# A change to a kernel

A Trainium2 kernel in raw Bass. Each change is traced through the code before it is run; then its result is given, and at the end why.

## The inputs

From the reference program:

~~~python
kernel_name = 'mk_macaron_d1_jaxref_r4_c60d41'
~~~

The reference program's inputs, by name, type and shape:

~~~text
L0_attn_x: float32 [16, 512, 256]
L0_attn_Wq: float32 [256, 256]
L0_attn_bq: float32 [256]
L0_attn_Wk: float32 [256, 256]
L0_attn_bk: float32 [256]
L0_attn_Wv: float32 [256, 256]
L0_attn_bv: float32 [256]
L0_attn_W0: float32 [256, 256]
L0_attn_b0: float32 [256]
L0_ffn_W_base: float32 [256, 256]
L0_ffn_b_base: float32 [256]
L0_ffn_W_enc: float32 [8, 256, 64]
L0_ffn_b_enc: float32 [8, 64]
L0_ffn_W_dec: float32 [8, 64, 256]
L0_ffn_b_dec: float32 [8, 256]
L0_ffn_W_down: float32 [8, 256, 64]
L0_ffn_b_down: float32 [8, 64]
L0_ffn_W_up: float32 [8, 64, 256]
L0_ffn_b_up: float32 [8, 256]
L0_ffn_connected_idx: int32 [8]
~~~

## The kernel

This version passes the check below. Parts that the changes do not touch are left out, as marked.

~~~python
from contextlib import ExitStack
import numpy as np
# ... lines 3 to 8 stand in the diff
ACT = mybir.ActivationFunctionType
AX = mybir.AxisListType
B, S, D = 16, 512, 256
H, HD = 16, 16
N, R = 8, 64
T = S // 128
C = D // 128
G = H // 4
NP = N // 2
# ... lines 18 to 23 left out
GT = D + 1 + R
CONST = dict(ident=128, half=N, less=N, cos=C * S, sin=C * S)
def constants():
    inv = (np.float32(1.0) / np.float32(10000.0) ** (np.arange(0, D, 2, dtype=np.float32) / np.float32(D)))
    ang = np.arange(S, dtype=np.float32)[:, None] * inv.astype(np.float32)[None, :]
    d = np.arange(D)
    cos = np.cos(ang)[:, d // 2].T.reshape(C, 128, S)
    sin = (np.sin(ang)[:, d // 2].T * np.where(d % 2, 1.0, -1.0)[:, None]).reshape(C, 128, S)
    n = np.arange(N)
    half = (np.arange(128)[:, None] // R == n[None, :] % 2)
    rows = [np.eye(128), half, np.tile(n - N, (128, 1)), *cos, *sin]
    return np.concatenate([r.astype(np.float32) for r in rows], axis=1)
class Batch:
    def __init__(self, number, odd):
        self.number, self.odd = number, odd % 2
    def __add__(self, d):
        return Batch(self.number + d, self.odd + d)
    def __sub__(self, d):
        return self + (-d)
def final(b):
# ... lines 44 to 49 stand in the diff
    def at(self, b, event):
        value = (b.number * self.per + event + 1) * self.unit
        return self.sem, max(value, 0) if isinstance(value, int) else value
QK = (("qk", 0, (15, 1)), ("ro1", 0, (16, 0)), ("ro2", 0, (17, 0)), ("ro3", 0, (18, 0)),
      ("ro1", 1, (17, 0)), ("ro2", 1, (18, 1)), ("ro3", 1, (19, 1)),
      ("qk", 2, (19, 0)), ("ro1", 2, (19, 1)), ("ro2", 2, (20, 1)), ("ro3", 2, (21, 1)),
      ("qk", 3, (20, 0)), ("ro1", 3, (20, 1)), ("ro2", 3, (22, 0)), ("ro3", 3, (23, 0)))
def schedule(do, i, now, old, new, load):
    p, n = i - 1, i + 1
    def step(name, *args):
        if name in do:
            do[name](*args)
    def dense(s, half):
        at = (s, half)
        if new and at == (16, 0): step("qk", n, 1)
        if now and half == 0 and s in (4, 8, 12, 16): step("mt", i, s // 4 - 1)
# ... lines 66 to 73 stand in the diff
            if at == (10, 0): step("zs", p, 1)
            for k, when in ((0, (13, 0)), (1, (14, 0)), (2, (16, 1)), (3, (17, 0))):
                if at == when:
                    step("gr", p, 1, k, 0)
                    step("gr", p, 1, k, 1)
            if at == (18, 0):
                step("cost", p, 1)
                step("pick", p, 1)
            if at == (21, 0): step("dn", p, 1)
        if new:
            if at == (0, 0): step("en", n, 0, 0)
            if at == (0, 1): step("en", n, 0, 1)
            if at == (1, 1): step("en", n, 0, 2)
            if at == (2, 0): step("en", n, 0, 3)
            if at == (2, 0): step("zs", n, 0)
            if at == (2, 1): step("gr", n, 0, 0, 0)
            if at == (3, 0): step("gr", n, 0, 0, 1)
            if at == (3, 1): step("gr", n, 0, 1, 0)
            if at == (4, 0):
                step("gr", n, 0, 1, 1)
# ... lines 94 to 101 stand in the diff
            if at == (11, 0): step("up", n, 0, 0)
            if at == (11, 1): step("st", n, 2, 0)
            if at == (12, 0): step("up", n, 0, 1)
            if at == (12, 1):
                step("st", n, 2, 1)
                step("rs", n, 2)
            if at == (13, 1):
                step("lx", n, 2, 0)
                step("lx", n, 2, 1)
            if at == (15, 0):
                step("tr", n, 2, 0)
                step("tr", n, 2, 1)
# ... lines 114 to 116 left out
        if old:
            if at == (1, 0): step("op", p, 1)
            if at == (1, 0): step("st", p, 1, 0)
            if at == (1, 1):
                step("st", p, 1, 1)
                step("rs", p, 1)
            if at == (3, 1): step("lx", p, 1, 0)
            if at == (4, 0): step("lx", p, 1, 1)
# ... lines 125 to 131 left out
        if old:
            if at == (22, 0): step("up", p, 1, 0)
            if at == (22, 1):
                step("up", p, 1, 1)
                step("store", p)
        if load:
            if at == (12, 1): step("load", i + 2)
            if at == (17, 0): step("st", i + 2, 0, 0)
            if at == (17, 1):
                step("st", i + 2, 0, 1)
                step("rs", i + 2, 0)
            if at == (18, 1):
                step("lx", i + 2, 0, 0)
                step("lx", i + 2, 0, 1)
        if at == (23, 0) and new:
            step("va", n, 0)
            step("va", n, 1)
        if at == (23, 1):
            if now: step("ot", i)
# ... lines 151 to 156 stand in the diff
                if 5 <= s < 21: step("s2", i, s - 5, half)
                if s < 16: step("s1", i, s, half)
                if s in (3, 7, 11, 15) and half: step("ms", i, s // 4)
                if 6 <= s < 22 and half == (s < 21): step("pv", i, s - 6)
            dense(s, half)
# ... lines 162 to 168 stand in the diff
    def one(i, number, odd):
        schedule(do, Batch(number, odd), now=0 <= i < B, old=1 <= i <= B, new=i + 1 < B, load=i + 2 < B)
    def known(i):
        one(i, i, i)
    for i in (-1, 0, 1):
        known(i)
    trips = (B - 4) // 2
# ... lines 176 to 178 left out
    for i in range(2 + 2 * trips, B + 1):
        known(i)
def macaron(nc, x_in, Wq, bq, Wk, bk, Wv, bv, W0, b0, W_base, b_base, W_enc, b_enc, W_dec, b_dec, W_down, b_down,
            W_up, b_up, connected_idx, const, out):
    with ExitStack() as ctx:
        def sb(name, shape, dt=F32):
            return ctx.enter_context(nc.sbuf_tensor(name, shape, dt))
        def sem(name):
# ... lines 187 to 194 stand in the diff
        bqk = sb("bqk", [128, 2, C])
        bd_t = sb("bd_t", [R, N])
        bd_sum = sb("bd_sum", [128, N])
        bdec = sb("bdec", [128, C, N])
        bv_bc, b0_bc = sb("bv_bc", [128, D]), sb("b0_bc", [128, D])
        be3 = sb("be3", [3, N * R], BF16)
        ones3 = sb("ones3", [3, 128], BF16)
        ones = sb("ones", [128, 128])
        cst = sb("cst", [128, sum(CONST.values())])
        ident_b = sb("ident_b", [128, 128], BF16)
        cidx = sb("cidx", [128, N])
        power = sb("power", [128, T, 1])
        ofs, v = 0, {}
        for name, width in CONST.items():
            v[name] = cst[:, ofs:ofs + width]
            ofs += width
        ident = v["ident"]
        xin = sb("xin", [128, T, D])
        x1 = [sb(f"x1_{o}", [128, T, D]) for o in range(2)]
# ... lines 214 to 222 stand in the diff
        loss = [sb(f"loss{f}", [128, N]) for f in range(2)]
        tiny = [sb(f"tiny{f}", [128, 4]) for f in range(2)]
# ... lines 225 to 234 stand in the diff
        stack = [[sb(f"stack{o}{a}", [KB + 2, H, S], BF16) for a in range(2)] for o in range(2)]
        va = sb("va", [128, T, H, 32])
        mx = sb("mx", [128, 2, 4 * T])
# ... lines 238 to 247 stand in the diff
        bank1, bank2, bank_o = ps[:, 0:2, :], ps[:, 2:4, :], ps[:, 4, :]
        late, early = ps[:, 5, :], [ps[:, 6, :], ps[:, 7, :]]
        def dense_bank(b, f, x):
            return late if f == 1 and not final(b) else early[x % 2]
        op_full = sig("op_full", 2)
        tr_full = [sig(f"tr_full{s}", C) for s in range(3)]
        en_full = [sig(f"en_full{f}", T) for f in range(2)]
        gr_full = [sig(f"gr_full{f}", NP) for f in range(2)]
# ... lines 256 to 260 left out
        mt_full = sig("mt_full", G)
        nt_full = sig("nt_full", T)
        ot_full = sig("ot_full", C)
        x_loaded = sig("x_loaded", 1, 16)
        stored = sig("stored", 1, 16)
        st_done = [sig(f"st_done{s}", T) for s in range(3)]
        mv_done = [sig(f"mv_done{s}", T) for s in range(3)]
# ... lines 268 to 273 stand in the diff
        z_step = [sig(f"z_step{f}", 5) for f in range(2)]
# ... lines 275 to 281 stand in the diff
        qb_done = sig("qb_done", 4)
        sh_done = sig("sh_done", 4)
        cos_done = sig("cos_done", 4)
        sin_done = sig("sin_done", 4)
        rope_done = sig("rope_done", 4)
        hi_done = sig("hi_done", 4)
        rest_done = sig("rest_done", 4)
        mi_done = sig("mi_done", 4)
        lo_done = sig("lo_done", 4)
# ... lines 291 to 303 left out
        rz_done = sig("rz_done", T)
        on_done = sig("on_done", T)
        oT_done = sig("oT_done", C)
        x2_done = sig("x2_done", 2)
        passed = sem("passed")
        s_first = sem("s_first")
        s_rest = sem("s_rest")
# ... lines 311 to 316 stand in the diff
        s_dec = sem("s_dec")
        s_ready = sem("s_ready")
        FIRST_LOADS, REST_LOADS = 8, 18
        block = ctx.enter_context(nc.Block())
        @block.sync
        def _(sp):
            x_view = x_in.rearrange("b (t p) d -> b p t d", p=128)
            o_view = out.rearrange("b (t p) d -> b p t d", p=128)
            def load(b):
                sp.wait_ge(*up_done[0].at(b - 1, 1))
                sp.dma_start(xin[:], x_view[b.number]).then_inc(x_loaded.sem, 16)
            def bring(signal, dst, src):
                sp.dma_start(dst, src).then_inc(signal, 16)
            enter(dict(load=load))
            with nc.allow_non_contiguous_dma(reason="small bias columns, once"):
                tables = CONST["ident"] + CONST["half"] + CONST["less"]
                bring(s_first, cst[:, 0:tables], const[:, 0:tables])
                bring(s_first, x1[0][0:1, 0:2, :],
                      b_enc.rearrange("(o a) r -> o a r", o=1).rearrange("o (a b) r -> o a (b r)", a=2))
# ... lines 336 to 342 stand in the diff
                for c in range(C):
                    bring(s_rest, wd_all[:, c], W_down[:, 128 * c:128 * c + 128, :].rearrange("n p r -> p n r"))
                    bring(s_rest, bqk[:, 0, c:c + 1], bq[128 * c:128 * c + 128].unsqueeze(1))
                    bring(s_rest, bqk[:, 1, c:c + 1], bk[128 * c:128 * c + 128].unsqueeze(1))
                bring(s_rest, wu_all[0:R], W_up.rearrange("n r d -> r n d"))
# ... lines 348 to 354 stand in the diff
                    bring(s_rest, w[:], a.rearrange("(c p) n -> p c n", p=128))
                bring(s_rest, bv_bc[:], bv.partition_broadcast(128))
                bring(s_rest, b0_bc[:], b0.partition_broadcast(128))
            def store(b):
                sp.wait_ge(*up_done[1].at(b, 1))
                sp.dma_start(o_view[b.number], x2[:]).then_inc(stored.sem, 16)
            def maxima(b, g):
# ... lines 362 to 365 left out
            def stack_up(b, k):
                sp.wait_ge(*lo_done.at(b, k))
# ... lines 368 to 370 left out
                for j, part in enumerate((Q_PARTS, K_PARTS)[k % 2]):
                    sp.dma_start(stack[b.odd][k % 2][HD * j:HD * j + HD, 8 * (k // 2):8 * (k // 2) + 8, :],
                                 scratch[b.odd][k][:, :, part, :].rearrange("h d n -> d h n")).then_inc(stacked[k].sem, 16)
            walk(sp, dict(load=load, store=store, mt=maxima, ro3=stack_up))
            sp.wait_ge(*stored.at(Batch(B - 1, 1), 0))
        @block.tensor
        def _(pe):
            def s1(b, hd, half):
# ... lines 379 to 393 left out
            def pv(b, n):
# ... lines 395 to 400 left out
                for a in range(4):
                    last = pe.matmul(bank_o[32 * a:32 * a + 32, :], va[:, t, 4 * g + a, :], pr[:, n % 2, a, :],
                                     start=(t == 0), stop=(t == T - 1))
                last.then_inc(pv_done.sem, 1)
            def maxima(b, g):
# ... lines 406 to 408 left out
                elif g == 1:
                    pe.wait_ge(*h_done[1].at(b - 1, 1))
                elif g == 2:
                    pe.wait_ge(*h_done[1].at(b - 1, T - 1))
                else:
                    pe.wait_ge(*r_done[1].at(b - 1, 1))
                pe.wait_ge(*mxl_done.at(b, g))
                pe.transpose(bank[0:32, 0:64].bitcast(BF16), mx2[:, g % 2, :, :].rearrange("p a b -> p (a b)"),
                             ident_b[:]).then_inc(mt_full.sem, 1)
            def transposed(b, s, c):
                bank = dense_bank(b, s, c)
                pe.wait_ge(*xn_done[s].at(b, T - 1))
                if s == 0:
                    pe.wait_ge(*va_done.at(b - 1, c))
# ... lines 423 to 428 stand in the diff
            def encode(b, f, t):
# ... lines 430 to 435 stand in the diff
                if f and t == 2 and not final(b):
# ... lines 437 to 444 stand in the diff
                late_f = f and not final(b)
                if part == 1:
                    pass
                elif p == 0:
                    pe.wait_ge(*h_done[f].at(b, T - 1))
                elif late_f or p >= 2:
                    pe.wait_ge(*r_done[f].at(b, p - (1 if late_f else 2)))
# ... lines 452 to 461 stand in the diff
                    last.then_inc(gr_full[f].sem, 1)
            def cost(b, f):
                bank = dense_bank(b, f, 0)
                pe.wait_ge(*z_step[f].at(b, 4))
                pe.wait_ge(*zm_done[f].at(b, 0))
                pe.matmul(bank[:, 0:N], ones[:], zt[f][:, 0, :], start=True, stop=False)
                pe.matmul(bank[:, 0:N], ones[:], z[f][:], start=False, stop=True).then_inc(cost_full[f].sem, 1)
            def down(b, f):
# ... lines 470 to 479 stand in the diff
                if half == 1:
                    pe.wait_ge(*(up_done[1].at(b, 0) if f and not final(b) else mid_done[f].at(b, 0)))
                elif f:
                    pe.wait_ge(*mid_done[1].at(b, 0))
# ... lines 484 to 493 stand in the diff
                if k == 0:
                    pe.wait_ge(*xT_done[2].at(b, C - 1))
                elif k >= 2:
# ... lines 497 to 503 stand in the diff
                pe.wait_ge(*qb_done.at(b, 2 + half))
# ... lines 505 to 511 stand in the diff
                bank = early[t % 2]
                if t >= 2:
                    pe.wait_ge(*on_done.at(b, t - 2))
                elif not final(b):
                    pe.wait_ge(*qb_done.at(b + 1, 2 + t))
                if t == 0:
                    pe.wait_ge(*raw_done.at(b, G - 1))
                for g in range(G):
                    last = pe.transpose(bank[:, 128 * g:128 * g + 128], raw[:, g, 128 * t:128 * t + 128], ident)
                last.then_inc(nt_full.sem, 1)
            def out_transposed(b):
                for c in range(C):
                    bank = early[c]
# ... lines 525 to 527 left out
                    for t in range(T):
                        last = pe.transpose(bank[:, 128 * t:128 * t + 128], on[:, t, 128 * c:128 * c + 128], ident)
                    last.then_inc(ot_full.sem, 1)
            def out_project(b, half):
                bank = late
                pe.wait_ge(*(x2_done.at(b, 0) if half else up_done[1].at(b - 1, 1)))
                if half == 0:
                    pe.wait_ge(*oT_done.at(b, C - 1))
                for t in range(2 * half, 2 * half + 2):
                    for c in range(C):
                        last = pe.matmul(bank[:, D * (t % 2):D * (t % 2) + D], oT[:, c, 128 * t:128 * t + 128],
                                         w_0[:, c, :], start=(c == 0), stop=(c == C - 1))
                last.then_inc(op_full.sem, 1)
# ... lines 541 to 547 stand in the diff
            last.then_inc(s_wt, 1)
            enter(do)
# ... lines 550 to 562 stand in the diff
            act.wait_ge(s_parts, 1)
            for n in range(3):
                act.dma_start(be3[n:n + 1, :], parts[0][0:1, n, :]).then_inc(s_row, 16)
            def s2(b, n, half):
                if half == 0:
                    act.wait_ge(*pv_done.at(b, n - 2))
                for a in range(2 * half, 2 * half + 2):
                    act.wait_ge(*s2_full.at(b, 4 * n + a))
                    act.activation(pr[:, n % 2, a, :], bank2[:, a % 2, :], ACT.Exp, scale=SCALE).then_inc(ex_done.sem, 1)
            def pv(b, n):
                g, t = divmod(n, T)
                if t == T - 1:
# ... lines 575 to 577 left out
                    act.copy(raw[:, g, :], bank_o).then_inc(raw_done.sem, 1)
            def maxima(b, g):
                bank = late
                act.wait_ge(*mt_full.at(b, g))
                act.wait_ge(*mq_done[g % 2].at(b, g // 2 - 1))
                act.copy(mT[:, g % 2, :], bank[0:32, 0:64].bitcast(BF16)).then_inc(mT_done.sem, 1)
            def transposed(b, s, c):
                if s < 2:
# ... lines 586 to 615 stand in the diff
                   .then_inc(qb_done.sem, 1)
            def high(b, k):
                act.wait_ge(*(put_done[k - 2].at(b, 0) if k >= 2 else put_done[k + 2].at(b - 1, 0)))
                act.wait_ge(*rope_done.at(b, k))
                act.copy(parts[k % 2][:, 0, :], qb[k % 2][:]).then_inc(hi_done.sem, 1)
            def middle(b, k):
                act.wait_ge(*rest_done.at(b, k))
                act.copy(parts[k % 2][:, 1, :], qb[k % 2][:]).then_inc(mi_done.sem, 1)
            def out_transposed(b):
                for c in range(C):
# ... lines 626 to 628 left out
                    act.copy(oT[:, c, :], early[c]).then_inc(oT_done.sem, 1)
            do = dict(s2=s2, pv=pv, mt=maxima, tr=transposed, en=encode, dn=down, qk=project,
                           ro2=high, ro3=middle, ot=out_transposed)
            enter(do)
            walk(act, do)
        @block.vector
        def _(dve):
            steps = [0]
            def link(ins):
                steps[0] += 1
                ins.then_inc(s_v, 1)
                dve.wait_ge(s_v, steps[0])
            def s1(b, hd, half):
# ... lines 642 to 645 left out
            def split_maxima(b, g):
# ... lines 647 to 650 left out
                dve.tensor_tensor(mx2[:, g % 2, 1, :], mx[:, g % 2, :], mx2[:, g % 2, 0, :], ALU.subtract)\
                   .then_inc(mxl_done.sem, 1)
            def statistics(b, s, half):
                src = (xin, x2, x1[b.odd])[s]
                dve.wait_ge(*(x_loaded.at(b, 0), x2_done.at(b, half), up_done[0].at(b, half))[s])
                for t in range(2 * half, 2 * half + 2):
                    dve.bn_stats(stats[s][:, t, :], src[:, t, :]).then_inc(st_done[s].sem, 1)
                for t in range(2 * half, 2 * half + 2):
                    dve.wait_ge(*st_done[s].at(b, t))
                    dve.sem_inc(passed, 1)
                    dve.bn_aggr(mv[s][:, t, :], stats[s][:, t, :]).then_inc(mv_done[s].sem, 1)
            def normalise(b, s, half):
                src = (xin, x2, x1[b.odd])[s]
                if half == 0:
                    if s == 2:
                        dve.wait_ge(*oT_done.at(b - 2, C - 1))
                    dve.wait_ge(*rs_done[s].at(b, 0))
# ... lines 668 to 673 stand in the diff
                if p == 0:
                    dve.wait_ge(*zm_done[f].at(b - 1, 0))
                bank = dense_bank(b, f, p)
                dve.wait_ge(*gr_full[f].at(b, p))
                dve.tensor_tensor_reduce(bank[:, 0:GT], bank[:, 0:GT], gram_w[:, p, :], 1.0, 0.0, ALU.mult, ALU.add,
                                         r[f][:, p:p + 1]).then_inc(r_done[f].sem, 1)
                if p == NP - 1:
                    dve.wait_ge(*r_done[f].at(b, NP - 1))
                    dve.tensor_tensor(z[f][:].rearrange("p (a e) -> p a e", e=2), r[f][:].unsqueeze(2).to_broadcast([128, NP, 2]),
                                      v["half"].rearrange("p (a e) -> p a e", e=2), ALU.mult).then_inc(zm_done[f].sem, 1)
            def cost(b, f):
                bank = dense_bank(b, f, 0)
                dve.wait_ge(*cost_full[f].at(b, 0))
                dve.tensor_copy(loss[f][:], bank[:, 0:N]).then_inc(loss_done[f].sem, 1)
            def choose(b, f):
                step, t = pick[f], tiny[f]
# ... lines 690 to 703 left out
            def up(b, f, half):
                bank = dense_bank(b, f, half)
# ... lines 706 to 708 left out
                dve.scalar_tensor_tensor(out=dst[:, q, :], in0=bank.rearrange("p (t d) -> p t d", d=D), scalar=0.5,
                                         in1=src[:, q, :], op0=ALU.mult, op1=ALU.add).then_inc(up_done[f].sem, 1)
            def values(b, half):
                if half == 0:
                    dve.wait_ge(*pv_done.at(b - 1, G * T - 1))
                bank = early[half]
                dve.wait_ge(*va_full.at(b, half))
                dve.tensor_tensor(va[:, 2 * half:2 * half + 2, :, 0:HD], bank.rearrange("p (t h d) -> p t h d", t=2, d=HD),
                                  bv_bc[:].rearrange("p (h d) -> p h d", d=HD).unsqueeze(1).to_broadcast([128, 2, H, HD]),
                                  ALU.add).then_inc(va_done.sem, 1)
            def swap(b, k):
                dve.wait_ge(*qb_done.at(b, k))
                dve.sem_inc(passed, 1)
                dve.stream_shuffle(qs[k % 2][:], qb[k % 2][:], [e ^ 1 for e in range(32)]).then_inc(sh_done.sem, 1)
                dve.wait_ge(*sh_done.at(b, k))
                dve.tensor_tensor(qs[k % 2][:], qs[k % 2][:], v["sin"][:, S * (k // 2):S * (k // 2) + S], ALU.mult).then_inc(sin_done.sem, 1)
            def low(b, k):
                dve.wait_ge(*mi_done.at(b, k))
                dve.tensor_tensor(parts[k % 2][:, 2, :], qb[k % 2][:], parts[k % 2][:, 1, :], ALU.subtract)\
                   .then_inc(lo_done.sem, 1)
            def natural(b, t):
# ... lines 730 to 732 left out
                rows = early[t % 2].rearrange("p (h e) -> p h e", e=32)
# ... lines 734 to 737 left out
            def out_project(b, half):
                if half == 0:
                    dve.wait_ge(*stored.at(b - 1, 0))
                    dve.wait_ge(*b0_done.at(b, 0))
                bank = late
                dve.wait_ge(*op_full.at(b, half))
# ... lines 744 to 750 stand in the diff
            link(dve.memset(ones[:], 1.0))
            link(dve.memset(ones3[:], 1.0))
# ... lines 753 to 759 stand in the diff
            link(dve.tensor_copy(parts[0][0:1, 1, :], be_rest))
# ... lines 761 to 774 stand in the diff
            link(dve.tensor_scalar(cidx[:], z[0][:], 0.0, float(N - 1), ALU.max, ALU.min))
            link(dve.tensor_scalar(gram_w[:, :, 0:D], w_dec, -2.0, None, ALU.mult))
            dve.wait_ge(s_wt, 2)
            for p in range(NP):
                for e in range(2):
                    q = slice(R * e, R * e + R)
                    dve.tensor_scalar(gram_w[q, p, D:D + 1], ps[q, 3, 10 * p + e:10 * p + e + 1], -1.0, None, ALU.mult)
                    dve.tensor_copy(gram_w[q, p, D + 1:GT], ps[q, 2, 128 * p + R * e:128 * p + R * e + R])
# ... lines 783 to 788 stand in the diff
        @block.gpsimd
        def _(pool):
            def deviations(b, s):
                pool.wait_ge(*mv_done[s].at(b, T - 1))
                pool.sem_inc(passed, 1)
                pool.tensor_scalar(rs[s][:], mv[s][:, :, 1:2], EPS, None, ALU.add).then_inc(eps_done[s].sem, 1)
                pool.wait_ge(*eps_done[s].at(b, 0))
                pool.tensor_tensor(rs[s][:], rs[s][:], power[:], ALU.pow).then_inc(rs_done[s].sem, 1)
            def bias_x1(b):
                pool.wait_ge(*xn_done[2].at(b, T - 1))
                x = x1[b.odd]
                pool.tensor_tensor(x[:], x[:], b0_bc[:].unsqueeze(1).to_broadcast([128, T, D]), ALU.add)\
                    .then_inc(b0_done.sem, 1)
            def rotate(b, k):
                q = qb[k % 2]
                pool.wait_ge(*sh_done.at(b, k))
                pool.tensor_tensor(q[:], q[:], v["cos"][:, S * (k // 2):S * (k // 2) + S], ALU.mult).then_inc(cos_done.sem, 1)
                pool.wait_ge(*cos_done.at(b, k))
                pool.wait_ge(*sin_done.at(b, k))
                pool.tensor_tensor(q[:], q[:], qs[k % 2][:], ALU.add).then_inc(rope_done.sem, 1)
            def rest(b, k):
                q = qb[k % 2]
                pool.wait_ge(*hi_done.at(b, k))
                pool.tensor_tensor(q[:], q[:], parts[k % 2][:, 0, :], ALU.subtract).then_inc(rest_done.sem, 1)
            def offsets(b, f):
                zs = z_step[f]
                pool.wait_ge(*loss_done[f].at(b - 1, 0))
                pool.wait_ge(*xT_done[f].at(b, C - 1))
                for c in range(C):
                    pool.sem_inc(passed, 1)
                    pool.tensor_scalar(zt[f][:, c, :], bdec[:, c, :], sx[f][:, c:c + 1], None, ALU.mult).then_inc(zs.sem, 1)
# ... lines 820 to 823 left out
                pool.wait_ge(*zs.at(b, 3))
                pool.sem_inc(passed, 1)
                pool.tensor_scalar(zt[f][:, 0, :], zt[f][:, 0, :], sxx[f][:, 0:1], sxx[f][:, 1:2], ALU.add, ALU.add)\
                    .then_inc(zs.sem, 1)
            def choose(b, f):
                if initial(b):
# ... lines 830 to 852 stand in the diff
        "L0_attn_b0", "L0_ffn_W_base", "L0_ffn_b_base", "L0_ffn_W_enc", "L0_ffn_b_enc", "L0_ffn_W_dec", "L0_ffn_b_dec",
        "L0_ffn_W_down", "L0_ffn_b_down", "L0_ffn_W_up", "L0_ffn_b_up", "L0_ffn_connected_idx"]
def kernel(**inputs):
    import concourse.bacc as bacc
    from concourse.bass_utils import run_bass_kernel_spmd
    nc = bacc.Bacc("TRN2", target_bir_lowering=False, num_devices=1, dynamic_dma_scratch_size=1024)
# ... lines 859 to 863 left out
    args.append(nc.dram_tensor("out_0_dram", (B, S, D), F32, kind="ExternalOutput").ap())
# ... lines 865 to 867 left out
~~~

## The check

Each version is built for the chip and then run in the instruction-level simulator with its race detector on. The run must end, and the outputs must be finite and agree with the reference within bounds. A version can fail by a data race, a semaphore race, a deadlock, NaN or inf, wrong values, a read of memory that it has not written, or a refusal by the build. The simulator fills memory that was never written with NaN and refuses most reads of bytes that still belong to an earlier tile.

## Change 1, to the kernel above

~~~diff
--- before.py
+++ after.py
@@ -3,6 +3,7 @@
 import concourse.bass as bass
 from concourse import mybir
 F32 = mybir.dt.float32
+FR = mybir.dt.float32r
 BF16 = mybir.dt.bfloat16
 I32 = mybir.dt.int32
 ALU = mybir.AluOpType
@@ -44,6 +45,8 @@
     return isinstance(b.number, int) and b.number == B - 1
 def initial(b):
     return isinstance(b.number, int) and b.number == 0
+def at_most_last(b):
+    return Batch(B - 1, B - 1) if isinstance(b.number, int) and b.number > B - 1 else b
 class Signal:
     def __init__(self, sem, per, unit=1):
         self.sem, self.per, self.unit = sem, per, unit
@@ -66,8 +69,10 @@
         if old:
             if at == (0, 0): step("op", p, 0)
             if at == (5, 0): step("tr", p, 1, 0)
+            if at == (5, 1): step("tl", p, 1, 0)
             if at == (5, 1): step("tr", p, 1, 1)
-            if at == (6, 0): step("en", p, 1, 0)
+            if at == (6, 0): step("tl", p, 1, 1)
+            if at == (6, 1): step("en", p, 1, 0)
             if at == (7, 0): step("en", p, 1, 1)
             if at == (8, 1): step("en", p, 1, 2)
             if at == (9, 0): step("en", p, 1, 3)
@@ -94,8 +99,8 @@
                 step("gr", n, 0, 2, 0)
             if at == (4, 1): step("gr", n, 0, 2, 1)
             if at == (5, 0): step("gr", n, 0, 3, 0)
-            if at == (5, 1): step("gr", n, 0, 3, 1)
-            if at == (6, 1):
+            if at == (6, 0): step("gr", n, 0, 3, 1)
+            if at == (7, 0):
                 step("cost", n, 0)
                 step("pick", n, 0)
             if at == (10, 0): step("dn", n, 0)
@@ -151,6 +156,8 @@
             if load:
                 step("tr", i + 2, 0, 0)
                 step("tr", i + 2, 0, 1)
+                step("tl", i + 2, 0, 0)
+                step("tl", i + 2, 0, 1)
     for s in range(24):
         for half in (0, 1):
             if now:
@@ -162,7 +169,7 @@
 def enter(do):
     first = Batch(0, 0)
     for name, args in (("load", ()), ("st", (0, 0)), ("st", (0, 1)), ("rs", (0,)), ("lx", (0, 0)), ("lx", (0, 1)),
-                       ("tr", (0, 0)), ("tr", (0, 1))):
+                       ("tr", (0, 0)), ("tr", (0, 1)), ("tl", (0, 0)), ("tl", (0, 1))):
         if name in do:
             do[name](first, *args)
 def walk(engine, do):
@@ -187,8 +194,9 @@
             return ctx.enter_context(nc.semaphore(name))
         def sig(name, per, unit=1):
             return Signal(sem(name), per, unit)
-        w_q, w_k, w_v, w_0, w_b = (sb(n, [128, C, D]) for n in ("w_q", "w_k", "w_v", "w_0", "w_b"))
-        w_e = sb("w_e", [128, C, N, R])
+        w_q, w_k, w_v, w_0 = (sb(n, [128, C, D]) for n in ("w_q", "w_k", "w_v", "w_0"))
+        w_eh, w_el = (sb(n, [128, C, N, R], FR) for n in ("w_eh", "w_el"))
+        w_bh, w_bl = (sb(n, [128, C, D], FR) for n in ("w_bh", "w_bl"))
         wd_all = sb("wd_all", [128, C, N, R])
         wu_all = sb("wu_all", [R + 1, N, D])
         gram_w = sb("gram_w", [128, NP, GT])
@@ -214,9 +222,10 @@
         x2 = sb("x2", [128, T, D])
         xn = [sb(f"xn{s}", [128, T, D + 1 if s < 2 else D]) for s in range(2)]
         xn.append(sb("xn2", [128, T, D]))
-        xT = [sb(f"xT{s}", [128, C, S]) for s in range(3)]
+        xh, xl = ([sb(f"{n}{f}", [128, C, S], FR) for f in range(2)] for n in ("xh", "xl"))
+        xT = sb("xT", [128, C, S])
         stats, mv, rs = ([sb(f"{n}{s}", [128, T, w]) for s in range(3)] for n, w in (("st", 6), ("mv", 2), ("rs", 1)))
-        h = [sb(f"h{f}", [128, T, N * R]) for f in range(2)]
+        h = sb("h", [128, T, N * R])
         sx, sxx = ([sb(f"{n}{f}", [128, C]) for f in range(2)] for n in ("sx", "sxx"))
         r = [sb(f"r{f}", [128, NP]) for f in range(2)]
         z = [sb(f"z{f}", [128, N]) for f in range(2)]
@@ -225,10 +234,10 @@
         key = [sb(f"key{f}", [128, 2, N]) for f in range(2)]
         adapter = [sb(f"adapter{f}", [128, 1], I32) for f in range(2)]
         zt = [sb(f"zt{f}", [128, C, N]) for f in range(2)]
-        wd = [sb(f"wd{f}", [128, C, R]) for f in range(2)]
-        wu = [sb(f"wu{f}", [R + 1, D]) for f in range(2)]
+        wdh, wdl = (sb(n, [128, C, R], FR) for n in ("wdh", "wdl"))
+        wu = sb("wu", [R + 1, D])
         bdn = [sb(f"bdn{f}", [R, 1]) for f in range(2)]
-        mid = [sb(f"mid{f}", [R + 1, S]) for f in range(2)]
+        mid = sb("mid", [R + 1, S])
         qb = [sb(f"qb{k}", [128, S]) for k in range(2)]
         qs = [sb(f"qs{k}", [128, S]) for k in range(2)]
         parts = [sb(f"parts{k}", [128, 3, S], BF16) for k in range(2)]
@@ -238,10 +247,12 @@
         mx2 = sb("mx2", [128, 2, 2, 4 * T], BF16)
         mT = sb("mT", [2 * 4 * T, 2, 128], BF16)
         pr = sb("pr", [128, 2, 4, S])
+        w_e = pr[:, 0, 0:2, :].rearrange("p c (n r) -> p c n r", r=R)
+        w_b = pr[:, 0, 2, :].rearrange("p (c d) -> p c d", d=D)
         raw = sb("raw", [128, G, S])
         rz = sb("rz", [128, 2, H])
         on = xn[2]
-        oT = xT[2]
+        oT = xT
         scratch = [[nc.dram_tensor(f"scratch{o}{k}", [8, HD, 3, S], BF16, kind="Internal").ap() for k in range(4)]
                    for o in range(2)]
         ps = ctx.enter_context(nc.psum_tensor("ps", [128, 8, 512], F32))
@@ -268,6 +279,8 @@
         rs_done = [sig(f"rs_done{s}", 1) for s in range(3)]
         eps_done = [sig(f"eps_done{s}", 1) for s in range(3)]
         xn_done = [sig(f"xn_done{s}", T) for s in range(3)]
+        xh_done = [sig(f"xh_done{s}", C) for s in range(2)]
+        xl_done = [sig(f"xl_done{s}", C) for s in range(2)]
         xT_done = [sig(f"xT_done{s}", C) for s in range(3)]
         h_done = [sig(f"h_done{f}", T) for f in range(2)]
         r_done = [sig(f"r_done{f}", NP) for f in range(2)]
@@ -275,7 +288,7 @@
         zm_done = [sig(f"zm_done{f}", 1) for f in range(2)]
         loss_done = [sig(f"loss_done{f}", 1) for f in range(2)]
         pick = [sig(f"pick{f}", 6) for f in range(2)]
-        sel = [sig(f"sel{f}", 3) for f in range(2)]
+        sel = [sig(f"sel{f}", 4) for f in range(2)]
         mid_done = [sig(f"mid_done{f}", 1) for f in range(2)]
         up_done = [sig(f"up_done{f}", 2) for f in range(2)]
         b0_done = sig("b0_done", 1)
@@ -311,6 +324,7 @@
         s_const = sem("s_const")
         s_fill = sem("s_fill")
         s_row = sem("s_row")
+        s_split = sem("s_split")
         s_wt = sem("s_wt")
         s_v = sem("s_v")
         s_parts = sem("s_parts")
@@ -336,7 +350,7 @@
                 bring(s_first, cidx[:].bitcast(I32), connected_idx.partition_broadcast(128))
                 for c in range(C):
                     bring(s_first, bdec[:, c], b_dec[:, 128 * c:128 * c + 128].rearrange("n p -> p n"))
-                bring(s_first, h[1][:, 0:2, :].rearrange("p a (b c) -> p (a b) c", c=D),
+                bring(s_first, raw[:, 0:2, :].rearrange("p a (b c) -> p (a b) c", c=D),
                       W_dec.rearrange("(a b) r d -> (b r) a d", b=2))
                 for c in range(C):
                     bring(s_first, w_e[:, c], W_enc[:, 128 * c:128 * c + 128, :].rearrange("n p r -> p n r"))
@@ -348,7 +362,8 @@
                 bring(s_rest, wu_all[R:R + 1], b_up.unsqueeze(0))
                 bring(s_rest, x2[R:R + 1, 0, :], b_base.unsqueeze(0))
                 bring(s_rest, bd_t[:], b_down.rearrange("n r -> r n"))
-                for w, a in ((w_b, W_base), (w_q, Wq), (w_k, Wk)):
+                bring(s_rest, w_b, W_base.rearrange("(c p) n -> p c n", p=128))
+                for w, a in ((w_q, Wq), (w_k, Wk)):
                     bring(s_rest, w[:], a.rearrange("(c p) n -> p c n", p=128))
                 bring(s_rest, cst[:, tables:], const[:, tables:])
                 for w, a in ((w_v, Wv), (w_0, W0)):
@@ -423,6 +438,7 @@
                     pe.wait_ge(*oT_done.at(b - 2, c))
                 if s == 1 and c > 0 and not final(b):
                     pe.wait_ge(*xT_done[1].at(b, c - 1))
+                    pe.wait_ge(*xl_done[1].at(b, c - 1))
                 for t in range(T):
                     last = pe.transpose(bank[:, 128 * t:128 * t + 128], xn[s][:, t, 128 * c:128 * c + 128], ident)
                 last.then_inc(tr_full[s].sem, 1)
@@ -430,6 +446,7 @@
                 bank = dense_bank(b, f, t)
                 late_f = f and not final(b)
                 if t == 0:
+                    pe.wait_ge(*xl_done[f].at(b, C - 1))
                     pe.wait_ge(*xT_done[f].at(b, C - 1))
                 elif late_f or t >= 2:
                     pe.wait_ge(*h_done[f].at(b, t - (1 if late_f else 2)))
@@ -437,8 +454,9 @@
                     pe.wait_ge(*mT_done.at(b + 1, 1))
                 pe.matmul(bank, ones3[:], be3[:], start=True, stop=False)
                 for c in range(C):
-                    last = pe.matmul(bank, xT[f][:, c, 128 * t:128 * t + 128], w_e[:, c].rearrange("p n r -> p (n r)"),
-                                     start=False, stop=(c == C - 1))
+                    for x, w in ((xh, w_eh), (xh, w_el), (xl, w_eh)):
+                        last = pe.matmul(bank, x[f][:, c, 128 * t:128 * t + 128], w[:, c].rearrange("p n r -> p (n r)"),
+                                         start=False, stop=(c == C - 1 and x is xl))
                 last.then_inc(en_full[f].sem, 1)
             def gram(b, f, p, part):
                 bank = dense_bank(b, f, p)
@@ -452,10 +470,10 @@
                 if f and p == 2 and part == 0 and not final(b):
                     pe.wait_ge(*mT_done.at(b + 1, 3))
                 for t in range(2 * part, 2 * part + 2):
-                    pe.matmul(bank[:, 0:D + 1], h[f][:, t, 128 * p:128 * p + 128], xn[f][:, t, :],
+                    pe.matmul(bank[:, 0:D + 1], h[:, t, 128 * p:128 * p + 128], xn[f][:, t, :],
                               start=(t == 0), stop=(t == T - 1), skip_group_check=True)
                     for e in range(2):
-                        hh = h[f][:, t, 128 * p + R * e:128 * p + R * e + R]
+                        hh = h[:, t, 128 * p + R * e:128 * p + R * e + R]
                         last = pe.matmul(bank[R * e:R * e + R, D + 1:GT], hh, hh, start=False, stop=(t == T - 1),
                                          skip_group_check=True)
                 if part == 1:
@@ -470,10 +488,13 @@
                 bank = dense_bank(b, f, 1)
                 if initial(b):
                     pe.wait_ge(s_rest, 16 * REST_LOADS)
-                    pe.wait_ge(s_fill, 5)
-                pe.wait_ge(*sel[f].at(b, 2))
-                for c in range(C):
-                    last = pe.matmul(bank[0:R, :], wd[f][:, c, :], xT[f][:, c, :], start=(c == 0), stop=(c == C - 1))
+                    pe.wait_ge(s_fill, 4)
+                    pe.wait_ge(s_split, 2)
+                pe.wait_ge(*sel[f].at(b, 3))
+                for c in range(C):
+                    for w, x in ((wdh, xh), (wdl, xh), (wdh, xl)):
+                        last = pe.matmul(bank[0:R, :], w[:, c, :], x[f][:, c, :], start=(c == 0 and w is wdh and x is xh),
+                                         stop=(c == C - 1 and x is xl))
                 last.then_inc(dn_full[f].sem, 1)
             def up(b, f, half):
                 bank = dense_bank(b, f, half)
@@ -484,10 +505,11 @@
                 for t in range(2 * half, 2 * half + 2):
                     o = bank[:, D * (t % 2):D * (t % 2) + D]
                     for c in range(C):
-                        pe.matmul(o, xT[f][:, c, 128 * t:128 * t + 128], w_b[:, c, :], start=(c == 0), stop=False)
+                        for n, (x, w) in enumerate(((xh, w_bh), (xh, w_bl), (xl, w_bh))):
+                            pe.matmul(o, x[f][:, c, 128 * t:128 * t + 128], w[:, c, :], start=(c == 0 and n == 0), stop=False)
                     if t == 0 and f == 0:
                         pe.wait_ge(*mid_done[f].at(b, 0))
-                    last = pe.matmul(o, mid[f][:, 128 * t:128 * t + 128], wu[f][:], start=False, stop=True)
+                    last = pe.matmul(o, mid[:, 128 * t:128 * t + 128], wu[:], start=False, stop=True)
                 last.then_inc(up_full[f].sem, 1)
             def project(b, k):
                 bank = early[k % 2]
@@ -497,7 +519,7 @@
                     pe.wait_ge(*qb_done.at(b, k - 2))
                 w, m = (w_q, w_k)[k % 2], k // 2
                 for c in range(C):
-                    last = pe.matmul(bank, w[:, c, 128 * m:128 * m + 128], xT[2][:, c, :], start=(c == 0), stop=(c == C - 1))
+                    last = pe.matmul(bank, w[:, c, 128 * m:128 * m + 128], xT[:, c, :], start=(c == 0), stop=(c == C - 1))
                 last.then_inc(qk_full.sem, 1)
             def values(b, half):
                 bank = early[half]
@@ -505,7 +527,7 @@
                 pe.wait_ge(*on_done.at(b - 1, 2 + half))
                 for t in range(2 * half, 2 * half + 2):
                     for c in range(C):
-                        last = pe.matmul(bank[:, D * (t % 2):D * (t % 2) + D], xT[2][:, c, 128 * t:128 * t + 128],
+                        last = pe.matmul(bank[:, D * (t % 2):D * (t % 2) + D], xT[:, c, 128 * t:128 * t + 128],
                                          w_v[:, c, :], start=(c == 0), stop=(c == C - 1))
                 last.then_inc(va_full.sem, 1)
             def natural(b, t):
@@ -541,7 +563,7 @@
             do = dict(s1=s1, s2=s2, pv=pv, mt=maxima, tr=transposed, en=encode, gr=gram, cost=cost, dn=down,
                           up=up, qk=project, va=values, nt=natural, ot=out_transposed, op=out_project)
             pe.wait_ge(s_first, 16 * FIRST_LOADS)
-            w_dec = h[1][:, 0:2, :].rearrange("p a (b c) -> p (a b) c", c=D)
+            w_dec = raw[:, 0:2, :].rearrange("p a (b c) -> p (a b) c", c=D)
             for p in range(NP):
                 for c in range(C):
                     last = pe.transpose(ps[:, c, 128 * p:128 * p + 128], w_dec[:, p, 128 * c:128 * c + 128], ident)
@@ -550,13 +572,14 @@
             pe.wait_ge(s_dec, 1)
             for p in range(NP):
                 for c in range(C):
-                    w = h[1][:, 2 + c, 128 * p:128 * p + 128]
+                    w = raw[:, 2 + c, 128 * p:128 * p + 128]
                     pe.matmul(ps[:, 2, 128 * p:128 * p + 128], w, w, start=(c == 0), stop=(c == C - 1))
                 for c in range(C):
-                    w = h[1][:, 2 + c, 128 * p:128 * p + 128]
+                    w = raw[:, 2 + c, 128 * p:128 * p + 128]
                     last = pe.matmul(ps[:, 3, 8 * p:8 * p + N], w, bdec[:, c, :], start=(c == 0), stop=(c == C - 1))
             last.then_inc(s_wt, 1)
             pe.wait_ge(s_row, 48)
+            pe.wait_ge(s_split, 1)
             walk(pe, do)
         @block.scalar
         def _(act):
@@ -586,30 +609,44 @@
                     if c == 0:
                         act.wait_ge(*z_step[s].at(b - 1, 4))
                         act.wait_ge(*up_done[s].at(b - 1, 1))
+                        if s == 0:
+                            act.wait_ge(*r_done[0].at(b - 1, NP - 1))
+                            act.wait_ge(*r_done[1].at(b - 3, NP - 1))
+                        else:
+                            act.wait_ge(*lo_done.at(at_most_last(b + 1), 3))
                     bank = dense_bank(b, s, c)
+                    spare = (h[:, 0, :], h[:, 1, :]) if s == 0 else (qb[0][:], qb[1][:])
+                    if c > 0:
+                        act.wait_ge(*xT_done[s].at(b, c - 1))
                     act.wait_ge(*tr_full[s].at(b, c))
-                    act.activation(xT[s][:, c, :], bank, ACT.Identity, accum_out=sx[s][:, c:c + 1])
-                    act.activation(bank, bank, ACT.Square, accum_out=sxx[s][:, c:c + 1]).then_inc(xT_done[s].sem, 1)
+                    act.copy(xh[s][:, c, :], bank).then_inc(xh_done[s].sem, 1)
+                    act.activation(spare[0], bank, ACT.Square, accum_out=sxx[s][:, c:c + 1])
+                    act.activation(spare[1], bank, ACT.Identity, accum_out=sx[s][:, c:c + 1]).then_inc(xT_done[s].sem, 1)
                 else:
                     if c == 0:
                         act.wait_ge(*x2_done.at(b - 2, 1))
                     act.wait_ge(*tr_full[s].at(b, c))
-                    act.copy(xT[s][:, c, :], early[c]).then_inc(xT_done[s].sem, 1)
+                    act.copy(xT[:, c, :], early[c]).then_inc(xT_done[s].sem, 1)
             def encode(b, f, t):
-                if t == 0:
-                    act.wait_ge(*r_done[f].at(b - 1, NP - 1))
+                if t == 0 and f == 0:
+                    act.wait_ge(*xT_done[0].at(b, C - 1))
+                if t == 0 and f == 1:
+                    act.wait_ge(*r_done[1].at(b - 1, NP - 1))
+                    act.wait_ge(*r_done[0].at(at_most_last(b + 2), NP - 1))
                 bank = dense_bank(b, f, t)
                 act.wait_ge(*en_full[f].at(b, t))
-                act.activation(h[f][:, t, :], bank, ACT.Relu).then_inc(h_done[f].sem, 1)
+                act.activation(h[:, t, :], bank, ACT.Relu).then_inc(h_done[f].sem, 1)
             def down(b, f):
                 bank = dense_bank(b, f, 1)
                 act.wait_ge(*dn_full[f].at(b, 0))
                 act.wait_ge(*sel[f].at(b, 1))
-                act.activation(mid[f][0:R, :], bank[0:R, :], ACT.Relu, bias=bdn[f][:, 0:1]).then_inc(mid_done[f].sem, 1)
+                act.activation(mid[0:R, :], bank[0:R, :], ACT.Relu, bias=bdn[f][:, 0:1]).then_inc(mid_done[f].sem, 1)
             def project(b, k):
                 bank = early[k % 2]
                 act.wait_ge(*qk_full.at(b, k))
                 act.wait_ge(*lo_done.at(b, k - 2))
+                if k == 0:
+                    act.wait_ge(*xT_done[1].at(b - 2, C - 1))
                 if initial(b):
                     act.wait_ge(s_rest, 16 * REST_LOADS)
                 act.activation(qb[k % 2][:], bank, ACT.Identity, bias=bqk[:, k % 2, k // 2:k // 2 + 1])\
@@ -668,6 +705,10 @@
                 for t in range(2 * half, 2 * half + 2):
                     dve.tensor_scalar(xn[s][:, t, 0:D], src[:, t, :], mv[s][:, t, 0:1], rs[s][:, t, :],
                                       ALU.subtract, ALU.mult).then_inc(xn_done[s].sem, 1)
+            def low_part(b, s, c):
+                bank = dense_bank(b, s, c)
+                dve.wait_ge(*xh_done[s].at(b, c))
+                dve.tensor_tensor(xl[s][:, c, :], bank, xh[s][:, c, :].bitcast(F32), ALU.subtract).then_inc(xl_done[s].sem, 1)
             def gram(b, f, p, part):
                 if part == 0:
                     return
@@ -744,7 +785,7 @@
                 q = slice(2 * half, 2 * half + 2)
                 dve.tensor_tensor(x2[:, q, :], bank.rearrange("p (t d) -> p t d", d=D), x1[b.odd][:, q, :], ALU.add)\
                    .then_inc(x2_done.sem, 1)
-            do = dict(s1=s1, ms=split_maxima, st=statistics, lx=normalise, gr=gram, cost=cost, pick=choose, up=up, va=values,
+            do = dict(s1=s1, ms=split_maxima, st=statistics, lx=normalise, tl=low_part, gr=gram, cost=cost, pick=choose, up=up, va=values,
                            ro1=swap, ro3=low, nt=natural,
                            op=out_project)
             dve.memset(power[:], -0.5).then_inc(s_const, 1)
@@ -753,7 +794,7 @@
             for o in range(2):
                 link(dve.memset(xn[o][:, :, D:D + 1], 1.0))
             dve.wait_ge(s_first, 16 * FIRST_LOADS)
-            w_dec = h[1][:, 0:2, :].rearrange("p a (b c) -> p (a b) c", c=D)
+            w_dec = raw[:, 0:2, :].rearrange("p a (b c) -> p (a b) c", c=D)
             be, be_rest = (x1[o][0:1, 0:2, :].rearrange("p a b -> p (a b)") for o in range(2))
             link(dve.tensor_copy(parts[0][0:1, 0, :], be))
             link(dve.tensor_tensor(be_rest, be, parts[0][0:1, 0, :], ALU.subtract))
@@ -761,14 +802,16 @@
             dve.tensor_tensor(parts[0][0:1, 2, :], be_rest, parts[0][0:1, 1, :], ALU.subtract).then_inc(s_parts, 1)
             link(dve.tensor_copy(ident_b[:], ident))
             enter(do)
+            link(dve.tensor_copy(w_eh[:], w_e))
+            dve.tensor_tensor(w_el[:], w_e, w_eh[:].bitcast(F32), ALU.subtract).then_inc(s_split, 1)
             link(dve.tensor_scalar(bdec[:], bdec[:], -2.0, None, ALU.mult))
             sq = key[0]
             link(dve.tensor_tensor(sq[:], bdec[:], bdec[:], ALU.mult))
             link(dve.tensor_tensor(bd_sum[:], sq[:, 0, :], sq[:, 1, :], ALU.add))
             link(dve.tensor_scalar(bd_sum[:], bd_sum[:], S / 4.0, None, ALU.mult))
             dve.wait_ge(s_wt, 1)
-            link(dve.tensor_copy(h[1][:, 2, :], ps[:, 0, :]))
-            dve.tensor_copy(h[1][:, 3, :], ps[:, 1, :]).then_inc(s_dec, 1)
+            link(dve.tensor_copy(raw[:, 2, :], ps[:, 0, :]))
+            dve.tensor_copy(raw[:, 3, :], ps[:, 1, :]).then_inc(s_dec, 1)
             link(dve.tensor_copy(z[0][:], cidx[:].bitcast(I32)))
             link(dve.tensor_scalar(z[1][:], z[0][:], 0.0, float(N), ALU.is_lt, ALU.mult))
             link(dve.tensor_tensor(z[0][:], z[0][:], z[1][:], ALU.add))
@@ -783,6 +826,8 @@
             link(dve.tensor_copy(power[:], power[:]))
             dve.tensor_copy(power[:], power[:]).then_inc(s_ready, 1)
             dve.wait_ge(s_rest, 16 * REST_LOADS)
+            link(dve.tensor_copy(w_bh[:], w_b))
+            dve.tensor_tensor(w_bl[:], w_b, w_bh[:].bitcast(F32), ALU.subtract).then_inc(s_split, 1)
             dve.tensor_tensor(wu_all[R:R + 1], wu_all[R:R + 1],
                               x2[R:R + 1, 0:1, :].to_broadcast([1, N, D]), ALU.add).then_inc(s_ready, 1)
             walk(dve, do)
@@ -830,23 +875,27 @@
                     pool.wait_ge(s_ready, 2)
                 pool.wait_ge(*pick[f].at(b, 5))
                 pool.wait_ge(*up_done[f].at(b - 1, 1))
+                pool.wait_ge(*(up_done[0].at(at_most_last(b + 2), 1) if f else up_done[1].at(b - 3, 1)))
                 pool.sem_inc(passed, 1)
                 n = pool.value_load(adapter[f][0:1, 0:1], min_val=0, max_val=N - 1)
-                pool.tensor_copy(wd[f][:], wd_all[:, :, bass.ds(n, 1), :].rearrange("p c o r -> p c (o r)"))\
-                    .then_inc(sel[f].sem, 1)
+                w = wd_all[:, :, bass.ds(n, 1), :].rearrange("p c o r -> p c (o r)")
+                pool.tensor_copy(wdh[:], w).then_inc(sel[f].sem, 1)
                 pool.tensor_copy(bdn[f][:], bd_t[:, bass.ds(n, 1)]).then_inc(sel[f].sem, 1)
-                pool.tensor_copy(wu[f][:], wu_all[:, bass.ds(n, 1), :].rearrange("p o d -> p (o d)")).then_inc(sel[f].sem, 1)
+                pool.wait_ge(*sel[f].at(b, 0))
+                pool.sem_inc(passed, 1)
+                pool.tensor_tensor(wdl[:], w, wdh[:].bitcast(F32), ALU.subtract).then_inc(sel[f].sem, 1)
+                pool.tensor_copy(wu[:], wu_all[:, bass.ds(n, 1), :].rearrange("p o d -> p (o d)")).then_inc(sel[f].sem, 1)
             do = dict(rs=deviations, b0=bias_x1, ro1=rotate, ro2=rest, zs=offsets, pick=choose)
             pool.wait_ge(s_const, 1)
             enter(do)
             pool.wait_ge(*rs_done[0].at(Batch(0, 0), 0))
+            pool.memset(mid[R:R + 1, :], 1.0).then_inc(s_fill, 1)
+            pool.wait_ge(s_fill, 1)
             for o in range(2):
-                pool.memset(mid[o][R:R + 1, :], 1.0).then_inc(s_fill, 1)
-                pool.wait_ge(s_fill, 2 * o + 1)
                 pool.memset(stack[o][1][KB:KB + 2, :, :], -1.0).then_inc(s_fill, 1)
-                pool.wait_ge(s_fill, 2 * o + 2)
+                pool.wait_ge(s_fill, o + 2)
             pool.memset(va[:, :, :, HD:2 * HD], 1.0).then_inc(s_fill, 1)
-            pool.wait_ge(s_fill, 5)
+            pool.wait_ge(s_fill, 4)
             pool.wait_ge(s_ready, 1)
             walk(pool, do)
 _INS = ["L0_attn_x", "L0_attn_Wq", "L0_attn_bq", "L0_attn_Wk", "L0_attn_bk", "L0_attn_Wv", "L0_attn_bv", "L0_attn_W0",
~~~

### Trace

1. Hunks in order.
- `FR`, `at_most_last`: new dtype and a batch clamp.
- Schedule: adds `tl p,1,0` at (5,1) and `tl p,1,1` at (6,0). Moves `en p,1,0` to (6,1), `gr n,0,3,1` to (6,0), `cost`/`pick n,0` to (7,0). Adds `tl i+2,0,c` at (23,1) and in `enter`.
- Buffers: `w_eh/w_el`, `w_bh/w_bl`, `xh/xl`, `wdh/wdl` in FR. `xT`, `h`, `wu`, `mid` become single. `w_e`, `w_b` alias `pr`. `w_dec` moves to `raw`.
- Semaphores: `xh_done`, `xl_done`, `s_split` are new, `sel` has 4 events, `s_fill` totals 4.
- PE: waits on `xl_done`, three FR matmuls per chunk in `encode`, `down`, `up`.
- ACT `transposed`: copy of the bank to `xh`, then Square and Identity into `spare`, new waits. `encode`, `down`, `project` get renamed buffers and waits.
- DVE: `low_part` reads the bank and `xh`. The prologue splits `w_e`, `w_b`.
- Pool: `choose` splits `wd`, fewer memsets.

2. The bank in `transposed`, s=0, batch 0, c=0, from `enter`. `dense_bank(b, 0, 0)` is `early[0]`, PSUM bank 6, all 128 partitions, 512 columns. PE writes it and increments `tr_full[0]` to 1. ACT then issues:
- `act.copy(xh[s][:, c, :], bank).then_inc(xh_done[s].sem, 1)`, value 1;
- `act.activation(spare[0], bank, ACT.Square, ...)`;
- `act.activation(spare[1], bank, ACT.Identity, ...).then_inc(xT_done[s].sem, 1)`.

All three read bank 6. The first one alone signals `xh_done`.

3. DVE `low_part(first, 0, 0)` takes the same `bank = dense_bank(b, s, c)`, waits `xh_done[0]` ≥ (0·2+0+1) = 1, and issues `dve.tensor_tensor(xl[s][:, c, :], bank, xh[s][:, c, :].bitcast(F32), ALU.subtract)`. Is this read of bank 6 ordered against ACT's Square and Identity reads? `low_part` is printed whole, and its only wait is `xh_done`; it has no wait on `xT_done[s]`. On the ACT side no wait on `xl_done` stands between the copy and the Square. Before this call in `enter`, DVE ran `st` and `lx`, whose waits (`x_loaded`, `st_done`, `rs_done`) come before ACT's work. So `xh_done` = 1 releases DVE at the moment ACT goes on to the Square. The Trainium skill, "PSUM — Partial Sum Buffer", states that any two of TensorE, ScalarE and VectorE on one bank and quadrant at once collide, a ScalarE read with a VectorE read included, and that colliding readers mostly get wrong data. Bank 6 has two unordered readers on different engines in all four quadrants.

4. Other trips. For c=1 in `enter`, bank 7 has the same pattern with `xh_done[0]` ≥ 2. For a middle iteration, i=5: at (23,1) `tl 7,0,c` waits `xh_done[0]` ≥ 15, 16, again with nothing on `xT_done[0]`. For s=1, p=4, the bank is `late` (bank 5): `tl 4,1,0` waits `xh_done[1]` ≥ 9 while ACT still has two reads of bank 5 to run. For final p=15 the banks are `early[0]`, `early[1]`. The missing order is in every call, the first in the prologue.

5. Overwrite of the bank by PE. For s=1, c=1, non-final, PE waits both `xT_done[1].at(b, 0)` and `xl_done[1].at(b, 0)` before refilling `late`. `encode` at t=0 waits `xl_done[f].at(b, C-1)` and `xT_done[f].at(b, C-1)`. Each semaphore counts in-order increments from a single engine, so c=0 is covered too. The write-after-read side is closed; these waits order PE only, not ACT against DVE.

6. Space per partition, as deltas. `w_e` 4 KiB becomes 8 (+4), `w_b` 2 becomes 4 (+2). Three `xT` of 4 KiB become five buffers (+8). `h` drops from 16 to 8 (−8), `wu` −1, `mid` −2, `wd` unchanged at two of 512 B. Net about +3 KiB. The total is not formed here.

7. Operand legality. FR tiles are written by compute engines only; `bring(s_first, w_e[:, c], ...)` and `bring(s_rest, w_b, ...)` target F32 views of `pr`, so no DMA casts. `low_part` has one PSUM input and one SBUF input. Pool touches SBUF only. Each FR matmul pairs FR with FR. `encode` mixes a bf16 first matmul and `up` an F32 last matmul into the group; on mixed groups and on ACT or Pool writing float32r, the Trainium skill does not say. A refusal by the build stays an open but unshown possibility.

8. Load counts. `s_first`: cst, b_enc, cidx, 2 bdec, W_dec, 2 w_e = 8. `s_rest`: 2×3, wu_all twice, x2, bd_t, w_b, w_q, w_k, cst, w_v, w_0, bv, b0 = 6+4+3+1+2+2 = 18. Both constants hold.

9. `s_split`, `s_fill`, `sel`. DVE increments `s_split` once after `s_first` and once after `s_rest`; PE waits 1 before `walk` and 2 in `down` of batch 0. ACT's first Exp into `pr` follows `s2_full` of batch 0, issued by PE after `dn 0,0` in iteration −1, hence after `s_split` = 2. `s_fill`: 1 + 2 + 1 = 4, matching the wait. `sel`: four increments, `wdh` (0), `bdn` (1), `wdl` (2), `wu` (3); ACT waits event 1 and PE event 3. The counts agree.

10. Shared `h` and `spare`. ACT `transposed(b, 0)` in iteration b−2 at (23,1) waits `r_done[0].at(b-1, 3)`, from (6,0) of that iteration, and `r_done[1].at(b-3, 3)`, from (17,0). Both come earlier. ACT `encode(p, 1, 0)` at (6,1) waits `r_done[0].at(p+2, 3)`, produced at (6,0) of the same iteration; for p=14, 15 the clamp gives batch 15, done in iteration 14. `encode(b, 0, 0)` waits `xT_done[0].at(b, 1)`, after the writes to `spare`. For s=1, `lo_done.at(p+1, 3)` came at (23,0) of the previous iteration. No cycle appears in these waits.

11. Pool `choose`. For f=0, batch n at (7,0): `up_done[1].at(n-3, 1)` from (22,1) of the previous iteration. For f=1, batch p at (18,0): `up_done[0].at(p+2, 1)` from (12,0). The single `wdh`, `wu`, `mid` alternate along these waits: ACT writes `mid` after `dn_full`, which follows `sel` event 3.

12. `raw` in the prologue. `raw[:, 2:4]` is written by DVE after `s_wt` ≥ 1 and read by PE after `s_dec`. The read of `w_dec` into `gram_w` precedes `s_ready`, and the first `act.copy(raw[:, g, :], ...)` comes in iteration 0, far behind it.

13. Weighing. The counts, the aliases and the shared buffers close on printed lines. The pair in step 3 has no ordering on any schedule: DVE's read of the bank in `low_part` against ACT's Square and Identity reads of it, first on bank 6 in `enter`. The forecast is a PSUM bank conflict, a data race. A build refusal over float32r or space ranks second, and a pass needs read-against-read on a bank to go unflagged.

Verdict before the run: it fails with a data race (chance of passing: 22 in 100).

### Result

The version failed with a data race.

~~~text
PsumBankConflict: PSUM bank conflict (core 0): DVE READ(ps) and the earlier Activation READ(ps) both use PSUM bank 6, partitions 0-31, and nothing orders them: the earlier instruction is Activation instruction #6 and engine DVE is only synchronized with Activation instructions through #4.
Prior Instruction I-5222 : ACT Activation out=[dt.float32@h_set+512:[[2048, 128], [1, 512]], dt.float32@sx0_set:[[2, 128], [1, 1]]] in=[dt.float32@ps_set+3072:[[4096, 128], [1, 512]], 0, 1, 0] func=ActivationFunctionType.Identity  update:S[xT_done0]++1
Current Instruction I-7269 : DVE TensorTensor wait:S[xh_done0]>=1 out=[dt.float32r@xl0_set:[[1024, 128], [1, 512]]] in=[dt.float32@ps_set+3072:[[4096, 128], [1, 512]], dt.float32@xh0_set:[[1024, 128], [1, 512]]] op=AluOpType.subtract  update:S[xl_done0]++1
~~~

## Trying a fix

Step 3 found this fault. DVE's TensorTensor waits only for `xh_done0` at 1, which covers Activation through #4, the copy; Activation #6, the Identity that raises `xT_done0`, still reads bank 6. `low_part` needs `xT_done[s].at(b, c)`, which also covers Square and every call.

~~~diff
--- before.py
+++ after.py
@@ -709,4 +709,5 @@
                 bank = dense_bank(b, s, c)
                 dve.wait_ge(*xh_done[s].at(b, c))
+                dve.wait_ge(*xT_done[s].at(b, c))
                 dve.tensor_tensor(xl[s][:, c, :], bank, xh[s][:, c, :].bitcast(F32), ALU.subtract).then_inc(xl_done[s].sem, 1)
             def gram(b, f, p, part):
~~~

`xT_done` rises with the last ACT read of the bank, so `low_part` follows all three reads for both values of `s`. ACT waits for no `xl_done` inside this sequence, so no cycle appears, and PE already waits for both signals before refilling the bank. Increments of `xT_done` come from ACT alone, in order. The remaining risk is a second fault hidden by the early stop: a race on the shared `h`, `qb` or `pr`, or float32r accuracy. Chance of passing: 77 in 100.

The patched version passed the check.

The run confirms that the added wait on `xT_done` orders the bank's readers, and that no second fault follows in the simulator; the patched version was not run on a chip. The patch cures the fault. It gives up running the subtraction of `low_part` beside ACT's Square and Identity, an overlap that one bank does not allow. Making the ACT Square wait for `xl_done` would be another place to order them; that version was not run.

## Why change 1 failed

The deciding rule is in the Trainium skill, "PSUM — Partial Sum Buffer": two engines must not access one bank and quadrant unordered, reads against reads included. Before the change, ACT was the only reader of this bank in `transposed`.

A chip can meet this fault too: where the two reads overlap in time, that page reports a `PSUM_COLLISION` error, status 1004, and mostly wrong data for colliding readers (not run here).

The trace in hindsight. Step 3 decided it, and the run bears it out.

The failing version was built and simulated, which settles the doubts of steps 6, 7 and 13: neither space nor float32r was refused, and the checker flags read against read.

Two claims rested on left-out lines. "in every call" in step 4 needs the bodies of `s1` and `s2`; the failing run shows only the first call. The time of `lo_done` in step 10 needs the lines that walk `QK`. The trace named no second fault, and the patched version passed without another repair; its counts, buffer waits and accuracy held in that run.

To carry over. When a change gives a PSUM bank a reader on a second engine, check that every access of the other engine to the same bank and quadrant is ordered before or after the new read. A wait on the instruction that produces its other operand does not order it against that engine's later accesses. Reads of one bank and quadrant from ScalarE and VectorE need ordering just as writes do.
